# A change to a kernel

A Trainium2 kernel in raw Bass. Each change is traced through the code before it is run; then its result is given, and at the end why.

## The inputs

The reference program's inputs, by name, type and shape:

~~~text
dense_ctx: float32 [1024, 16]
ids: int32 [1024, 32]
tbl_0: float32 [1250, 64]
tbl_1: float32 [12500, 64]
tbl_2: float32 [12500, 64]
tbl_3: float32 [125000, 64]
tbl_4: float32 [125000, 64]
tbl_5: float32 [12500, 64]
tbl_6: float32 [125000, 64]
tbl_7: float32 [1250, 64]
tbl_8: float32 [1000, 64]
tbl_9: float32 [12500, 64]
tbl_10: float32 [1000, 64]
tbl_11: float32 [12500, 64]
tbl_12: float32 [1250, 64]
tbl_13: float32 [1000, 64]
tbl_14: float32 [12500, 64]
tbl_15: float32 [1250, 64]
tbl_16: float32 [1000, 64]
tbl_17: float32 [12500, 64]
tbl_18: float32 [1000, 64]
tbl_19: float32 [1250, 64]
tbl_20: float32 [1250, 64]
tbl_21: float32 [1000, 64]
tbl_22: float32 [1000, 64]
tbl_23: float32 [12500, 64]
tbl_24: float32 [1000, 64]
tbl_25: float32 [1250, 64]
tbl_26: float32 [1250, 64]
tbl_27: float32 [1250, 64]
tbl_28: float32 [1000, 64]
tbl_29: float32 [1000, 64]
tbl_30: float32 [1000, 64]
tbl_31: float32 [1000, 64]
W_top1: float32 [208, 512]
b_top1: float32 [512]
W_top2: float32 [512, 256]
b_top2: float32 [256]
W_top3: float32 [256, 1]
L0_rec_W1: float32 [128, 1024]
L0_rec_b1: float32 [128]
L0_rec_W2: float32 [128, 2048]
L0_rec_b2: float32 [128]
~~~

## The kernel

This version passes the check below.

~~~python
import concourse.bass as bass
from concourse import mybir
from contextlib import ExitStack
B = 1024
F = 32
D = 64
O = 128
H = 64
DENSE = 16
HID1, HID2 = 512, 256
M1, M2 = HID1 // 128, HID2 // 128
P = 128
CB = 8
N = CB * D
CHUNKS = B // CB
PAIRS = CHUNKS // 2
BT = B // P
GS = P // F
PAIR_GATHERS = 2 * CB // GS
ROW = B * D + 1024
SH = P // F
HALF = F // 2
REM = 2 * HALF
K1 = HALF // SH
K2 = F // SH - K1
A2 = H // F
T_NEAR = A2 * K1
T_DMA = 2
T_FAR = T_NEAR + K2
T_SPLIT = T_FAR + 1
T_WHOLE = T_NEAR + A2 * K2 - T_SPLIT
U = 6
def build_dlrm(nc, a):
    fp32 = mybir.dt.float32
    fp32r = mybir.dt.float32r
    i32 = mybir.dt.int32
    ALU = mybir.AluOpType
    ACT = mybir.ActivationFunctionType
    ctx = ExitStack()
    with ctx:
        def sb(name, shape, dt=fp32):
            return ctx.enter_context(nc.sbuf_tensor(name, shape, dt))
        def ps(name, shape):
            return ctx.enter_context(nc.psum_tensor(name, shape, fp32))
        def sem(name):
            return ctx.enter_context(nc.semaphore(name))
        emb = nc.dram_tensor("emb_rows", [2 * F, ROW], fp32, kind="Internal")
        ids_n = sb("ids_n", [PAIRS, GS, PAIR_GATHERS, F], i32)
        ids_f = sb("ids_f", [PAIRS, PAIR_GATHERS, F * GS])
        table_row = sb("table_row", [P, 1])
        idx_all = sb("idx_all", [P, PAIR_GATHERS, PAIRS], i32)
        gathered = [sb(f"gathered_{s}", [P, PAIR_GATHERS, D]) for s in range(3)]
        ident = sb("ident", [P, P])
        bias1 = sb("bias1", [P, 1])
        bias2 = sb("bias2", [P, 1])
        w1T = sb("w1T", [P, K1, O])
        w1remT = sb("w1remT", [3 * REM, 2, O], fp32r)
        w2T = sb("w2T", [P, T_WHOLE, O])
        w2hi = sb("w2hi", [P, T_SPLIT, O], fp32r)
        w2lo = sb("w2lo", [P, T_SPLIT, O], fp32r)
        w16hi = sb("w16hi", [P, HALF], fp32r)
        h0 = [sb(f"h0_{s}", [P, N]) for s in range(2)]
        near = [sb(f"near_{s}", [P, K1, N]) for s in range(3)]
        far = [sb(f"far_{s}", [P, K2, N]) for s in range(2)]
        rem_b = sb("rem_b", [HALF * GS, PAIR_GATHERS, D])
        rem_prod = sb("rem_prod", [HALF * GS, PAIR_GATHERS * D])
        rem_hi = sb("rem_hi", [HALF * GS, PAIR_GATHERS * D], fp32r)
        rem_lo = sb("rem_lo", [HALF * GS, PAIR_GATHERS * D], fp32r)
        rem_parts = [sb(f"rem_parts_{s}", [3 * REM, N], fp32r) for s in range(2)]
        prod1 = sb("prod1", [P, K1, N])
        x1 = sb("x1", [P, N])
        x1rep = sb("x1rep", [P, A2, N])
        pnear = sb("pnear", [P, A2, K1, N])
        pfar = sb("pfar", [P, A2, K2, N])
        phi = sb("phi", [P, T_SPLIT, N], fp32r)
        plo = sb("plo", [P, T_SPLIT, N], fp32r)
        sums1 = sb("sums1", [P, B])
        z1 = sb("z1", [P, B])
        z2 = sb("z2", [P, B])
        dense_n = sb("dense_n", [P, BT, DENSE])
        wt1a = sb("wt1a", [P, HID1])
        wt1b = sb("wt1b", [P, HID1])
        wt2 = sb("wt2", [P, HID1 // P, HID2])
        wt3 = sb("wt3", [P, HID2 // P])
        bt1 = sb("bt1", [P, HID1 // P])
        bt2 = sb("bt2", [P, HID2 // P])
        y = sb("y", [1, B])
        acc1 = [ps(f"acc1_{s}", [P, N]) for s in range(2)]
        acc2 = [ps(f"acc2_{s}", [P, N]) for s in range(2)]
        x1p = [ps(f"x1p_{s}", [P, A2 * N]) for s in range(2)]
        tp = [x1p[1][:, h * N:(h + 1) * N] for h in range(2)]
        top_acc = [acc1[0], acc1[1], x1p[0][:, 0:N], x1p[0][:, N:2 * N]]
        w1n = near[2][:, 0:2, :].rearrange("o a n -> o (a n)")
        w1rem = [near[2][:, 2, 3 * REM * u:3 * REM * (u + 1)] for u in range(2)]
        w2n = far[1][:, :, :].rearrange("o a n -> o (a n)")
        w1wide = prod1[:, :, :].rearrange("o a n -> o (a n)")
        w2wide = pnear[:, :, :, :].rearrange("o a k n -> o (a k n)")
        w2staged = pfar[:, 0, :, :]
        w1staged = pfar[:, 1, 0, :]
        hid1 = [near[2][:, :, :], near[0][:, :, :]]
        hid2 = [prod1[:, 2 * h:2 * h + 2, :] for h in range(2)]
        w1_in = sem("w1_in")
        w2_in = sem("w2_in")
        small_in = sem("small_in")
        top_in = sem("top_in")
        ids_in = sem("ids_in")
        ids_float = sem("ids_float")
        ids_turned = sem("ids_turned")
        idx_all_ready = sem("idx_all_ready")
        lookups_begun = sem("lookups_begun")
        rows_gathered = [sem(f"rows_gathered_{s}") for s in range(3)]
        emb_stored = sem("emb_stored")
        top_zero = sem("top_zero")
        ident_zero = sem("ident_zero")
        ident_ready = sem("ident_ready")
        w1_step = sem("w1_step")
        w1_staged = sem("w1_staged")
        w1_second = sem("w1_second")
        w2_wide = sem("w2_wide")
        w2_second = sem("w2_second")
        far_staged = sem("far_staged")
        near_staged = sem("near_staged")
        part_hi = sem("part_hi")
        p1_first = sem("p1_first")
        tp_filled = sem("tp_filled")
        tp_copied = sem("tp_copied")
        near_in = [sem(f"near_in_{s}") for s in range(3)]
        far_in = [sem(f"far_in_{s}") for s in range(2)]
        x1rep_in = sem("x1rep_in")
        x1p_ready = sem("x1p_ready")
        rem_b_in = sem("rem_b_in")
        rem_in = sem("rem_in")
        rem_prod_ready = sem("rem_prod_ready")
        rem_hi_ready = sem("rem_hi_ready")
        rem_lo_ready = sem("rem_lo_ready")
        stores_begun = sem("stores_begun")
        copies_begun = sem("copies_begun")
        p1_ready = sem("p1_ready")
        pnear_ready = sem("pnear_ready")
        pfar_ready = sem("pfar_ready")
        hi_dma_ready = sem("hi_dma_ready")
        minus_ready = sem("minus_ready")
        lo_begun = sem("lo_begun")
        lo_dma_in = sem("lo_dma_in")
        lo_dma_used = sem("lo_dma_used")
        sums1_copied = sem("sums1_copied")
        hi_near_ready = sem("hi_near_ready")
        hi_far_ready = sem("hi_far_ready")
        lo_near_ready = sem("lo_near_ready")
        lo_far_ready = sem("lo_far_ready")
        hi_near_used = sem("hi_near_used")
        far_used = sem("far_used")
        lo_used = sem("lo_used")
        acc1_ready = sem("acc1_ready")
        acc2_ready = sem("acc2_ready")
        z1_ready = sem("z1_ready")
        z2_ready = sem("z2_ready")
        dense_placed = sem("dense_placed")
        top_mm = sem("top_mm")
        top_ready = sem("top_ready")
        y_mm = sem("y_mm")
        y_ready = sem("y_ready")
        y_stored = sem("y_stored")
        GATHERS = 16 * PAIR_GATHERS
        STORES = 16 * 2
        LOADS = 16 * (1 + K1)
        SMALL_DMAS = 3
        TOP_DMAS = 7
        def diagonals(wide, shift, row0=0):
            base = wide[:, 64 * row0 + shift:64 * row0 + shift + 1]
            return bass.AP(base.tensor, base.offset, [list(base.ap[0]), [SH, K1], [65, F], [1, SH]])
        def in_tiles(staged):
            return staged.rearrange("o (k i q) -> o k i q", k=K1, i=F)
        def columns(staged):
            return [staged[:, k * P:(k + 1) * P] for k in range(K1)]
        def flat(t):
            return t.rearrange("p k o -> p (k o)")
        W1_TURN = (columns(w1staged), P)
        REM_TURN = (w1rem, 3 * REM)
        FAR_TURNS = [(columns(w2staged[:, h, :]), P) for h in range(A2)]
        NEAR_TURNS = [(columns(w2staged[:, A2 + h, :]), P) for h in range(A2)]
        DENSE_TURNS = [([dense_n[:, 4 * h + t, :] for t in range(4)], DENSE) for h in range(2)]
        N_TURNS = 2 + len(FAR_TURNS) + len(NEAR_TURNS) + len(DENSE_TURNS)
        TOP_ORDER = [*range(0, M1), *range(2 * M1, 2 * M1 + M2), *range(M1, 2 * M1), *range(2 * M1 + M2, 2 * M1 + 2 * M2)]
        TOP_ACC = {n: top_acc[t % len(top_acc)] for t, n in enumerate(TOP_ORDER)}
        PARTS = [range(T_FAR, T_SPLIT), range(0, K1), range(K1, T_NEAR), range(T_NEAR, T_FAR)]
        def all_steps(step):
            for c in range(CHUNKS):
                step(c, c // U, c % U, c)
        def within(at, ahead):
            return at is None or at + ahead < CHUNKS
        def begun(at):
            return at is None or at > 0
        def store_copy(eng, f0, pair, s):
            dst = bass.AP(emb, f0 * ROW + pair * (2 * N), [[ROW, F], [PAIR_GATHERS * D, GS], [1, PAIR_GATHERS * D]])
            eng.dma_start(dst, gathered[s][:, :, :]).then_inc(emb_stored, 16)
        def load_h0(eng, col, s2, s3):
            eng.dma_start(h0[s2][:, :], bass.AP(emb, col, [[ROW, F], [0, SH], [1, N]])).then_inc(near_in[s3], 16)
        def load_near_tiles(eng, col, s3, ks):
            for k in ks:
                src = bass.AP(emb, SH * k * ROW + col, [[ROW, F], [ROW, SH], [1, N]])
                eng.dma_start(near[s3][:, k, :], src).then_inc(near_in[s3], 16)
        def load_near(eng, col, s2, s3):
            load_h0(eng, col, s2, s3)
            load_near_tiles(eng, col, s3, range(K1))
        def replicate_x1(eng, halves):
            for h in halves:
                src = x1[F * h:F * (h + 1), :].unsqueeze(1).to_broadcast([F, SH, N])
                eng.dma_start(x1rep[:, h, :], src).then_inc(x1rep_in, 16)
        block = ctx.enter_context(nc.Block())
        @block.gpsimd
        def _(pool):
            nc.gpsimd.memset(ident[:, :], 0.0).then_inc(ident_zero, 1)
            pool.wait_ge(ident_zero, 1)
            nc.gpsimd.affine_select(out=ident[:, :], in_=ident[:, :], compare_op=ALU.not_equal, fill=1.0,
                                    base=0, pattern=[[-1, P]], channel_multiplier=1).then_inc(ident_ready, 1)
            nc.gpsimd.memset(wt1a[0:H, :], 0.0)
            nc.gpsimd.memset(z1[0:H, :], 0.0).then_inc(top_zero, 1)
            pool.wait_ge(idx_all_ready, 1)
            def gather(g, pair, s):
                nc.gpsimd.indirect_dma_start(
                    out=gathered[s][:, g, :], out_offset=None, in_=a["tables"],
                    in_offset=bass.IndirectOffsetOnAxis(ap=idx_all[:, g, pair:pair + 1], axis=0)).then_inc(rows_gathered[s], 16)
            def remainder_products(pair, s):
                pool.wait_ge(rem_b_in, 16 * pair + 16)
                if pair:
                    pool.wait_ge(rem_lo_ready, pair)
                nc.gpsimd.tensor_tensor(rem_prod[:, :], gathered[s][0:HALF * GS, :, :].rearrange("p g d -> p (g d)"),
                                        rem_b[:, :, :].rearrange("p g d -> p (g d)"), ALU.mult).then_inc(rem_prod_ready, 1)
            def low_parts(c):
                pool.wait_ge(minus_ready, c + 1)
                pool.sem_inc(lo_begun, 1)
                nc.gpsimd.dma_start(plo[:, 0:T_DMA, :], pnear[:, 0, 0:T_DMA, :], accum_op=ALU.add
                                    ).then_inc(lo_dma_in, 16)
            for pair in range(3):
                for g in range(PAIR_GATHERS):
                    gather(g, pair, pair)
                pool.sem_inc(lookups_begun, 1)
            def remainder_low(pair):
                pool.wait_ge(rem_hi_ready, pair + 1)
                nc.gpsimd.tensor_tensor(rem_lo[:, :], rem_prod[:, :], rem_hi[:, :].bitcast(fp32),
                                        ALU.subtract).then_inc(rem_lo_ready, 1)
            def step(c, turn, u, at):
                pair, odd = turn * (U // 2) + u // 2, u % 2
                if not odd and begun(at) and within(at, 2):
                    remainder_low(pair + 1)
                if within(at, 2):
                    pool.wait_ge(acc1_ready, c + 2)
                    pool.wait_ge(near_in[(u + 2) % 3], LOADS * (turn * (U // 3)) + LOADS * ((u + 2) // 3 + 1))
                    nc.gpsimd.tensor_tensor(prod1[:, :, :], near[(u + 2) % 3][:, :, :],
                                            h0[odd][:, :].unsqueeze(1).to_broadcast([P, K1, N]), ALU.mult
                                            ).then_inc(p1_ready, 1)
                low_parts(c)
                if odd and within(at, 3):
                    remainder_products(pair + 2, (u // 2 + 2) % 3)
                if within(at, 7 - odd):
                    if not odd:
                        if at == 0:
                            pool.wait_ge(p1_ready, 3)
                        pool.wait_ge(emb_stored, STORES * pair + STORES)
                        pool.wait_ge(rem_prod_ready, pair + 1)
                    for g in range(2 * odd, 2 * odd + 2):
                        gather(g, pair + 3, u // 2)
            for pair in range(2):
                remainder_products(pair, pair)
                remainder_low(pair)
            all_steps(step)
        @block.sync
        def _(sp):
            sp.dma_start(ids_n[:, :, :, :], a["ids"].rearrange("(r q g) f -> r q g f", q=GS, g=PAIR_GATHERS)
                         ).then_inc(ids_in, 16)
            sp.dma_start(table_row[:, :], a["table_rows"]).then_inc(ids_in, 16)
            sp.dma_start(w1n, a["L0_rec_W1"]).then_inc(w1_in, 16)
            sp.dma_start(w2n, a["L0_rec_W2"]).then_inc(w2_in, 16)
            sp.dma_start(bias1[:, :], a["L0_rec_b1"].rearrange("(p one) -> p one", one=1)).then_inc(small_in, 16)
            sp.dma_start(bias2[:, :], a["L0_rec_b2"].rearrange("(p one) -> p one", one=1)).then_inc(small_in, 16)
            sp.dma_start(dense_n[:, :, :], a["dense_ctx"].rearrange("(t p) c -> p t c", p=P)).then_inc(small_in, 16)
            def load_far(col, s):
                for k in range(K2):
                    src = bass.AP(emb, SH * (K1 + k) * ROW + col, [[ROW, F], [ROW, SH], [1, N]])
                    sp.dma_start(far[s][:, k, :], src).then_inc(far_in[s], 16)
            def move_upper(pair, s):
                if pair:
                    sp.wait_ge(rem_prod_ready, pair)
                sp.dma_start(rem_b[:, :, :], gathered[s][HALF * GS:F * GS, :, :]).then_inc(rem_b_in, 16)
            def place_remainder(pair):
                sp.wait_ge(rem_lo_ready, pair + 1)
                if pair >= 2:
                    sp.wait_ge(acc1_ready, 2 * pair - 2)
                for b, part in enumerate((rem_hi, rem_hi, rem_lo)):
                    home = rem_parts[pair % 2][b * REM:(b + 1) * REM, :].rearrange("r (w n) -> r w n", w=2)
                    sp.dma_start(home.bitcast(fp32), part[:, :].bitcast(fp32)).then_inc(rem_in, 16)
            def store_rows(pair, s, fills):
                sp.wait_ge(rows_gathered[s], GATHERS * fills)
                sp.sem_inc(stores_begun, 1)
                for f0 in (0, F):
                    store_copy(sp, f0, pair, s)
            sp.wait_ge(rows_gathered[0], GATHERS)
            store_copy(sp, 0, 0, 0)
            move_upper(0, 0)
            sp.wait_ge(emb_stored, STORES)
            load_h0(sp, 0, 0, 0)
            load_near_tiles(sp, 0, 0, range(0, K1 // 2))
            load_near(sp, N, 1, 1)
            store_rows(1, 1, 1)
            move_upper(1, 1)
            place_remainder(0)
            load_far(0, 0)
            sp.wait_ge(emb_stored, 2 * STORES)
            sp.wait_ge(z1_ready, 1)
            replicate_x1(sp, [0])
            place_remainder(1)
            sp.wait_ge(tp_copied, 2)
            sp.wait_ge(p1_ready, 1)
            load_near(sp, 2 * N, 0, 2)
            sp.wait_ge(w2_wide, 1)
            sp.wait_ge(w2_second, 1)
            load_far(N, 1)
            def load_top():
                sp.wait_ge(top_zero, 1)
                sp.dma_start(wt1a[0:DENSE, :], a["W_top1"][2 * O - H:2 * O - H + DENSE, :]).then_inc(top_in, 16)
                sp.dma_start(wt1a[H:P, :], a["W_top1"][0:O - H, :]).then_inc(top_in, 16)
                sp.dma_start(wt1b[:, :], a["W_top1"][O - H:2 * O - H, :]).then_inc(top_in, 16)
                sp.dma_start(wt2[:, :, :], a["W_top2"].rearrange("(k p) n -> p k n", p=P)).then_inc(top_in, 16)
                with nc.allow_non_contiguous_dma(reason="short columns of biases"):
                    sp.dma_start(wt3[:, :], a["W_top3"].rearrange("(k p) one -> p (k one)", p=P)).then_inc(top_in, 16)
                    sp.dma_start(bt1[:, :], a["b_top1"].rearrange("(k p) -> p k", p=P)).then_inc(top_in, 16)
                    sp.dma_start(bt2[:, :], a["b_top2"].rearrange("(k p) -> p k", p=P)).then_inc(top_in, 16)
            def step(c, turn, u, at):
                pair, odd = turn * (U // 2) + u // 2, u % 2
                if within(at, 1):
                    sp.wait_ge(z1_ready, c + 2)
                    sp.sem_inc(copies_begun, 1)
                    sp.wait_ge(x1p_ready, c + 1)
                    replicate_x1(sp, range(A2))
                if within(at, 3):
                    sp.wait_ge(pnear_ready, c + 1)
                    sp.wait_ge(p1_ready, c + 2)
                    if odd:
                        sp.wait_ge(emb_stored, STORES * (pair + 3))
                    load_near(sp, (c + 3) * N, 1 - odd, u % 3)
                if not odd and begun(at) and within(at, 2):
                    place_remainder(pair + 1)
                if not odd and within(at, 5):
                    store_rows(pair + 2, (u // 2 + 2) % 3, turn + (u // 2 + 2) // 3 + 1)
                    move_upper(pair + 2, (u // 2 + 2) % 3)
                if within(at, 2):
                    sp.wait_ge(pfar_ready, c + 1)
                    load_far((c + 2) * N, odd)
                if at == 3:
                    load_top()
            all_steps(step)
            sp.wait_ge(y_ready, 2)
            sp.dma_start(a["out"].rearrange("b one -> one b"), y[:, :]).then_inc(y_stored, 16)
            sp.wait_ge(y_stored, 16)
        @block.vector
        def _(dve):
            dve.wait_ge(ids_in, 32)
            nc.vector.tensor_copy(ids_f[:, :, :].rearrange("r g (f q) -> r g f q", q=GS),
                                  ids_n[:, :, :, :].rearrange("r q g f -> r g f q")).then_inc(ids_float, 1)
            dve.wait_ge(ids_turned, 1)
            nc.vector.tensor_scalar(idx_all[:, :, :], tp[0][:, 0:PAIR_GATHERS * PAIRS].rearrange(
                "p (g r) -> p g r", g=PAIR_GATHERS), table_row[:, :], None, ALU.add).then_inc(idx_all_ready, 1)
            dve.wait_ge(w1_in, 16)
            dve.wait_ge(lookups_begun, 1)
            w1im = w1n.rearrange("o (i m) -> o i m", i=F)
            w1mi = w1n.rearrange("o (m i) -> o i m", i=F)
            wide1 = w1wide.rearrange("o (i m) -> o i m", m=2 * F)
            nc.vector.tensor_tensor(wide1[:, :, 0:F], w1im, w1mi, ALU.add)
            nc.vector.tensor_tensor(wide1[:, :, F:2 * F], w1im, w1mi, ALU.add)
            for u in range(2):
                last = nc.vector.memset(w1rem[u], 0.0)
            last.then_inc(w1_step, 1)
            dve.wait_ge(w1_step, 1)
            nc.vector.tensor_copy(w1wide[:, 0:65 * (F - 1) + 1:65], w1n[:, 0:(F + 1) * (F - 1) + 1:F + 1]).then_inc(w1_step, 1)
            w16 = w1wide[:, HALF:HALF + 65 * (HALF - 1) + 1:65]
            nc.vector.tensor_copy(w16hi[:, :], w16).then_inc(w1_step, 1)
            dve.wait_ge(w1_step, 3)
            nc.vector.tensor_copy(in_tiles(w1staged), diagonals(w1wide, 0)).then_inc(w1_staged, 1)
            for u in range(2):
                hi0, lo1, hi2 = (w1rem[u][:, b * REM + u:(b + 1) * REM:2] for b in range(3))
                nc.vector.tensor_copy(hi0, w16hi[:, :].bitcast(fp32))
                nc.vector.tensor_tensor(lo1, w16, w16hi[:, :].bitcast(fp32), ALU.subtract)
                last = nc.vector.tensor_copy(hi2, w16hi[:, :].bitcast(fp32))
            last.then_inc(w1_second, 1)
            dve.wait_ge(w2_in, 16)
            wide2 = w2wide.rearrange("o (h m) -> o h m", m=2 * F)
            nc.vector.tensor_copy(wide2[:, :, 0:F], w2n.rearrange("o (h m) -> o h m", m=F)).then_inc(w2_wide, 1)
            dve.wait_ge(w2_wide, 1)
            dve.wait_ge(w2_second, 1)
            for h in range(A2):
                last = nc.vector.tensor_copy(in_tiles(w2staged[:, h, :]), diagonals(w2wide, SH * K1, F * h))
            last.then_inc(far_staged, 1)
            dve.wait_ge(tp_filled, 1)
            nc.vector.tensor_copy(flat(w1T[:, :, :]), tp[0][:, 0:K1 * P]).then_inc(tp_copied, 1)
            dve.wait_ge(tp_filled, 2)
            nc.vector.tensor_copy(flat(w1remT[:, :, :]), tp[1][0:3 * REM, 0:2 * P]).then_inc(tp_copied, 1)
            dve.wait_ge(top_zero, 1)
            for h in range(2):
                dve.wait_ge(tp_filled, 3 + h)
                nc.vector.tensor_copy(z1[0:DENSE, h * N:(h + 1) * N], tp[h][0:DENSE, :]).then_inc(tp_copied, 1)
            def low_weights(n):
                tiles = PARTS[n]
                hi, lo = (flat(w[:, tiles.start:tiles.stop, :]) for w in (w2hi, w2lo))
                dve.wait_ge(part_hi, n + 1)
                nc.vector.tensor_tensor(lo, tp[n % 2][:, 0:len(tiles) * O], hi.bitcast(fp32), ALU.subtract).then_inc(tp_copied, 1)
            def products1(s, ks):
                return nc.vector.tensor_tensor(prod1[:, ks, :], near[s][:, ks, :],
                                               h0[s][:, :].unsqueeze(1).to_broadcast([P, len(range(K1)[ks]), N]), ALU.mult)
            dve.wait_ge(near_in[0], LOADS)
            products1(0, slice(0, K1 // 2)).then_inc(p1_first, 1)
            products1(0, slice(K1 // 2, K1)).then_inc(p1_ready, 1)
            dve.wait_ge(tp_filled, 5)
            dve.wait_ge(part_hi, 1)
            nc.vector.tensor_copy(flat(w2T[:, :, :]), tp[0][:, len(PARTS[0]) * O:K2 * O])
            low_weights(0)
            low_weights(1)
            dve.wait_ge(acc1_ready, 1)
            dve.wait_ge(near_in[1], LOADS)
            products1(1, slice(0, K1)).then_inc(p1_ready, 1)
            for n in range(2, len(PARTS)):
                low_weights(n)
            def products2(out, h0part, s, k):
                return nc.vector.tensor_tensor(
                    out, h0part.unsqueeze(1).to_broadcast([P, A2, k, N]),
                    x1p[s][:, :].rearrange("p (a n) -> p a n", a=A2).unsqueeze(2).to_broadcast([P, A2, k, N]), ALU.mult)
            def low(parts, whole):
                return nc.vector.tensor_tensor(plo[:, parts, :], whole, phi[:, parts, :].bitcast(fp32), ALU.subtract)
            def step(c, turn, u, at):
                odd = u % 2
                dve.wait_ge(x1p_ready, c + 1)
                dve.wait_ge(near_in[u % 3], LOADS * (turn * (U // 3)) + LOADS * (u // 3 + 1))
                if begun(at):
                    dve.wait_ge(lo_near_ready, c)
                    dve.wait_ge(hi_dma_ready, c)
                    dve.wait_ge(lo_dma_in, 16 * c)
                products2(pnear[:, :, :, :], near[u % 3][:, :, :], odd, K1).then_inc(pnear_ready, 1)
                dve.wait_ge(far_in[odd], 16 * K2 * (turn * (U // 2)) + 16 * K2 * (u // 2 + 1))
                if begun(at):
                    dve.wait_ge(lo_far_ready, c)
                    dve.wait_ge(far_used, c)
                products2(pfar[:, :, :, :], far[odd][:, :, :], odd, K2).then_inc(pfar_ready, 1)
                dve.wait_ge(hi_near_ready, c + 1)
                if begun(at):
                    dve.wait_ge(lo_used, c)
                low(slice(T_DMA, T_NEAR), pnear[:, :, :, :].rearrange("p a k n -> p (a k) n")[:, T_DMA:T_NEAR, :]).then_inc(lo_near_ready, 1)
                dve.wait_ge(hi_far_ready, c + 1)
                low(slice(T_NEAR, T_SPLIT), pfar[:, :, :, :].rearrange("p a k n -> p (a k) n")[:, 0:T_SPLIT - T_NEAR, :]
                    ).then_inc(lo_far_ready, 1)
                if at in (CHUNKS - 2, CHUNKS - 1):
                    half = slice(0, B // 2) if at == CHUNKS - 2 else slice(B // 2, B)
                    dve.wait_ge(z1_ready, at + 1)
                    nc.vector.tensor_copy(z1[H:P, half], sums1[H:P, half]).then_inc(sums1_copied, 1)
            all_steps(step)
        @block.tensor
        def _(pe):
            pe.wait_ge(ident_ready, 1)
            pe.wait_ge(ids_float, 1)
            for g in range(PAIR_GATHERS):
                mm = nc.tensor.transpose(tp[0][:, g * PAIRS:(g + 1) * PAIRS], ids_f[:, g, :],
                                         ident[0:PAIRS, 0:PAIRS])
            mm.then_inc(ids_turned, 1)
            pe.wait_ge(idx_all_ready, 1)
            def turn(n, sources, rows):
                if n >= 2:
                    pe.wait_ge(tp_copied, n - 1)
                for k, src in enumerate(sources):
                    mm = nc.tensor.transpose(tp[n % 2][0:rows, k * P:(k + 1) * P], src, ident[:, :])
                mm.then_inc(tp_filled, 1)
            pe.wait_ge(w1_staged, 1)
            turn(0, *W1_TURN)
            pe.wait_ge(w1_second, 1)
            turn(1, *REM_TURN)
            def top1(n):
                h, m = n // M1, n % M1
                cols, mc, acc = slice(h * N, (h + 1) * N), slice(m * P, (m + 1) * P), TOP_ACC[n]
                nc.tensor.matmul(acc[:, :], wt1a[:, mc], z1[:, cols], start=True, stop=False)
                nc.tensor.matmul(acc[:, :], wt1b[:, mc], z2[:, cols], start=False, stop=True).then_inc(top_mm, 1)
            pe.wait_ge(small_in, 16 * SMALL_DMAS)
            for h in range(2):
                turn(2 + h, *DENSE_TURNS[h])
            pe.wait_ge(far_staged, 1)
            turn(4, *FAR_TURNS[1])
            pe.wait_ge(near_staged, 1)
            turn(5, *NEAR_TURNS[0])
            def keep_running(count):
                for _ in range(count):
                    nc.tensor.matmul(acc2[1][:, :], w1T[:, 0, :], flat(w1T[:, 0:N // O, :]), start=True, stop=True)
            def tiles1(s, ks):
                for k in ks:
                    nc.tensor.matmul(acc1[s][:, :], w1T[:, k, :], prod1[:, k, :], start=(k == 0), stop=False)
            def remainder1(s, pair):
                nc.tensor.matmul(acc1[s][:, :], w1remT[:, s, :], rem_parts[pair % 2][:, :],
                                 start=False, stop=True).then_inc(acc1_ready, 1)
            def layer1(s, pair):
                tiles1(s, range(K1))
                remainder1(s, pair)
            def high(s, parts):
                for t in parts:
                    nc.tensor.matmul(acc2[s][:, :], w2lo[:, t, :], phi[:, t, :], start=(t == T_DMA), stop=False)
                    mm = nc.tensor.matmul(acc2[s][:, :], w2hi[:, t, :], phi[:, t, :], start=False, stop=(t == T_SPLIT - 1))
                return mm
            def low(s, parts):
                for t in parts:
                    mm = nc.tensor.matmul(acc2[s][:, :], w2hi[:, t, :], plo[:, t, :], start=False, stop=False)
                return mm
            def whole(s):
                for k in range(T_WHOLE):
                    mm = nc.tensor.matmul(acc2[s][:, :], w2T[:, k, :], pfar[:, 1, K2 - T_WHOLE + k, :], start=False, stop=False)
                return mm
            keep_running(2)
            pe.wait_ge(p1_first, 1)
            tiles1(0, range(0, K1 // 2))
            pe.wait_ge(p1_ready, 1)
            tiles1(0, range(K1 // 2, K1))
            pe.wait_ge(rem_in, 48)
            remainder1(0, 0)
            turn(6, *NEAR_TURNS[1])
            turn(7, *FAR_TURNS[0])
            pe.wait_ge(p1_ready, 2)
            layer1(1, 0)
            pe.wait_ge(x1p_ready, 1)
            keep_running(4)
            pe.wait_ge(pnear_ready, 1)
            keep_running(4)
            def step(c, turn, u, at):
                pair, odd = turn * (U // 2) + u // 2, u % 2
                pe.wait_ge(hi_near_ready, c + 1)
                if at is None or at >= 2:
                    pe.wait_ge(z2_ready, c - 1)
                high(odd, range(T_DMA, T_NEAR))
                if within(at, 2):
                    pe.wait_ge(p1_ready, c + 3)
                    pe.wait_ge(rem_in, 48 * (pair + 2))
                    pe.wait_ge(z1_ready, c + 1)
                    layer1(odd, pair + 1)
                elif at == CHUNKS - 2:
                    pe.wait_ge(top_in, 16 * TOP_DMAS)
                    pe.wait_ge(tp_copied, N_TURNS)
                    pe.wait_ge(z1_ready, CHUNKS - 1)
                else:
                    pe.wait_ge(z1_ready, CHUNKS)
                    pe.wait_ge(sums1_copied, 1)
                    top1(0)
                    top1(1)
                    pe.wait_ge(pfar_ready, CHUNKS - 1)
                    top1(2)
                    top1(3)
                pe.wait_ge(hi_dma_ready, c + 1)
                high(odd, range(0, T_DMA)).then_inc(hi_near_used, 1)
                pe.wait_ge(pfar_ready, c + 1)
                whole(odd).then_inc(far_used, 1)
                pe.wait_ge(lo_dma_in, 16 * c + 16)
                low(odd, range(0, T_DMA)).then_inc(lo_dma_used, 1)
                pe.wait_ge(lo_near_ready, c + 1)
                low(odd, range(T_DMA, T_NEAR))
                pe.wait_ge(lo_far_ready, c + 1)
                low(odd, range(T_NEAR, T_SPLIT)).then_inc(lo_used, 1)
                pe.wait_ge(hi_far_ready, c + 1)
                high(odd, range(T_NEAR, T_SPLIT)).then_inc(acc2_ready, 1)
            all_steps(step)
            def top_done(n):
                first = (n - 2 * M1) // M2 * M1 + M1 - 1 if n >= 2 * M1 else None
                free = TOP_ORDER.index(n) - len(top_acc) + 1
                return free if first is None else max(free, TOP_ORDER.index(first) + 1)
            def top2(h):
                for m in range(M2):
                    n = 2 * M1 + h * M2 + m
                    pe.wait_ge(top_ready, top_done(n))
                    for k in range(M1):
                        mm = nc.tensor.matmul(TOP_ACC[n][:, :], wt2[:, k, m * P:(m + 1) * P],
                                              hid1[h][:, k, :], start=(k == 0), stop=(k == M1 - 1))
                    mm.then_inc(top_mm, 1)
            def top3(h):
                pe.wait_ge(top_ready, TOP_ORDER.index(2 * M1 + h * M2 + M2 - 1) + 1)
                for k in range(M2):
                    mm = nc.tensor.matmul(acc2[h][0:1, :], wt3[:, k:k + 1], hid2[h][:, k, :],
                                          start=(k == 0), stop=(k == M2 - 1))
                mm.then_inc(y_mm, 1)
            top2(0)
            pe.wait_ge(z2_ready, CHUNKS)
            pe.wait_ge(sums1_copied, 2)
            for n in range(M1, 2 * M1):
                pe.wait_ge(top_ready, top_done(n))
                top1(n)
            top3(0)
            top2(1)
            top3(1)
        @block.scalar
        def _(act):
            def relu_sums(out, acc, bias, z, c, ready):
                for b in range(CB):
                    cols = slice(b * D, (b + 1) * D)
                    ins = nc.scalar.activation(out[:, cols], acc[:, cols], ACT.Relu, bias=bias[:, :],
                                               accum_out=z[:, bass.ds(c * CB + b, 1)])
                ins.then_inc(ready, 1)
            def layer1(c, s):
                relu_sums(x1, acc1[s], bias1, sums1, c, z1_ready)
            def layer2(c, s):
                act.wait_ge(acc2_ready, c + 1)
                relu_sums(acc2[s], acc2[s], bias2, z2, c, z2_ready)
            def remainder_hi(pair):
                act.wait_ge(rem_prod_ready, pair + 1)
                if pair:
                    act.wait_ge(rem_in, 48 * pair)
                nc.scalar.copy(rem_hi[:, :], rem_prod[:, :]).then_inc(rem_hi_ready, 1)
            act.wait_ge(ident_ready, 1)
            nc.scalar.activation(y[0:1, 0:1], ident[0:1, 0:1], ACT.Relu)
            act.wait_ge(w2_in, 16)
            nc.scalar.copy(w2wide.rearrange("o (h m) -> o h m", m=2 * F)[:, :, F:2 * F],
                           w2n.rearrange("o (h m) -> o h m", m=F)).then_inc(w2_second, 1)
            def high_weights(n):
                tiles = PARTS[n]
                act.wait_ge(tp_filled, 5 + n)
                nc.scalar.copy(flat(w2hi[:, tiles.start:tiles.stop, :]), tp[n % 2][:, 0:len(tiles) * O]).then_inc(part_hi, 1)
            act.wait_ge(rows_gathered[0], GATHERS)
            store_copy(nc.scalar, F, 0, 0)
            act.wait_ge(emb_stored, STORES)
            load_near_tiles(nc.scalar, 0, 0, range(K1 // 2, K1))
            remainder_hi(0)
            act.wait_ge(w2_second, 1)
            act.wait_ge(w2_wide, 1)
            for h in range(A2):
                last = nc.scalar.copy(in_tiles(w2staged[:, A2 + h, :]), diagonals(w2wide, 0, F * h))
            last.then_inc(near_staged, 1)
            high_weights(0)
            high_weights(1)
            remainder_hi(1)
            act.wait_ge(small_in, 16 * SMALL_DMAS)
            act.wait_ge(acc1_ready, 1)
            layer1(0, 0)
            act.wait_ge(z1_ready, 1)
            replicate_x1(nc.scalar, [1])
            for n in range(2, len(PARTS)):
                high_weights(n)
            def copy_x1rep(s):
                nc.scalar.copy(x1p[s][:, :], x1rep[:, :, :].rearrange("p a n -> p (a n)")).then_inc(x1p_ready, 1)
            act.wait_ge(x1rep_in, 16 * A2)
            copy_x1rep(0)
            def top_relu(n):
                second, h, m = n >= 2 * M1, *divmod(n % (2 * M1), M2 if n >= 2 * M1 else M1)
                act.wait_ge(top_mm, TOP_ORDER.index(n) + 1)
                nc.scalar.activation((hid2 if second else hid1)[h][:, m, :], TOP_ACC[n][:, :], ACT.Relu,
                                     bias=(bt2 if second else bt1)[:, m:m + 1]).then_inc(top_ready, 1)
            def step(c, turn, u, at):
                pair, odd = turn * (U // 2) + u // 2, u % 2
                if within(at, 1):
                    act.wait_ge(acc1_ready, c + 2)
                    act.wait_ge(x1rep_in, 16 * A2 * c + 16 * A2)
                    layer1(c + 1, 1 - odd)
                act.wait_ge(pnear_ready, c + 1)
                if begun(at):
                    act.wait_ge(hi_near_used, c)
                products = pnear[:, :, :, :].rearrange("p a k n -> p (a k) n")
                if begun(at):
                    act.wait_ge(lo_dma_used, c)
                nc.scalar.activation(plo[:, 0:T_DMA, :], products[:, 0:T_DMA, :], ACT.Copy, scale=-1.0).then_inc(minus_ready, 1)
                nc.scalar.copy(phi[:, T_DMA:T_NEAR, :], products[:, T_DMA:T_NEAR, :]).then_inc(hi_near_ready, 1)
                act.wait_ge(pfar_ready, c + 1)
                if begun(at):
                    act.wait_ge(acc2_ready, c)
                nc.scalar.copy(phi[:, T_NEAR:T_SPLIT, :], pfar[:, :, :, :].rearrange("p a k n -> p (a k) n")[:, 0:T_SPLIT - T_NEAR, :]).then_inc(hi_far_ready, 1)
                if within(at, 1):
                    act.wait_ge(x1rep_in, 16 * A2 * c + 32 * A2)
                    if begun(at):
                        act.wait_ge(pfar_ready, c)
                    else:
                        act.wait_ge(tp_copied, N_TURNS)
                    copy_x1rep(1 - odd)
                nc.scalar.copy(phi[:, 0:T_DMA, :], products[:, 0:T_DMA, :]).then_inc(hi_dma_ready, 1)
                if odd and within(at, 3):
                    remainder_hi(pair + 2)
                if at == CHUNKS - 1:
                    for n in TOP_ORDER[0:M1]:
                        top_relu(n)
                if begun(at):
                    layer2(c - 1, 1 - odd)
            all_steps(step)
            layer2(CHUNKS - 1, 1)
            for n in TOP_ORDER[M1:]:
                top_relu(n)
            for h in range(2):
                act.wait_ge(y_mm, h + 1)
                nc.scalar.copy(y[0:1, h * N:(h + 1) * N], acc2[h][0:1, :]).then_inc(y_ready, 1)
def kernel(**inputs):
    import numpy as _np
    import concourse.bacc as _bacc
    from concourse import mybir as _mybir
    from concourse.bass_utils import run_bass_kernel_spmd as _run
    nc = _bacc.Bacc("TRN2", target_bir_lowering=False, num_devices=1)
    tables = [_np.asarray(inputs.pop(f"tbl_{f}")) for f in range(F)]
    first_row = _np.cumsum([0] + [t.shape[0] for t in tables[:-1]])
    inputs["tables"] = _np.concatenate(tables, axis=0)
    inputs["table_rows"] = _np.repeat(first_row.astype(_np.float32), GS)[:, None]
    arrays, aps = {}, {}
    for name, value in inputs.items():
        v = _np.ascontiguousarray(value)
        arrays[f"in_{name}"] = v
        aps[name] = nc.dram_tensor(f"in_{name}", v.shape, _mybir.dt.from_np(v.dtype), kind="ExternalInput").ap()
    aps["out"] = nc.dram_tensor("out_y", (B, 1), _mybir.dt.float32, kind="ExternalOutput").ap()
    build_dlrm(nc, aps)
    r = _run(nc, [arrays], core_ids=[0])
    return r.results[0]["out_y"]
~~~

## The check

Each version is built for the chip and then run in the instruction-level simulator with its race detector on. The run must end, and the outputs must be finite and agree with the reference within bounds. A version can fail by a data race, a semaphore race, a deadlock, NaN or inf, wrong values, a read of memory that it has not written, or a refusal by the build. The simulator fills memory that was never written with NaN and refuses most reads of bytes that still belong to an earlier tile. The race detector takes semaphore waits and drains, with what follows from them, as order. Queue order serves between TensorE's matmuls and transposes, except in the row-tile case below; on another engine it does not order a compute instruction's write after an earlier compute instruction's read, whatever the distance. It also counts as data races, when nothing orders them, two engines on one PSUM bank and 32-partition quadrant, reads included; two matmuls from different row tiles of one tiling mode into one bank and quadrant; and two Pool instructions in which different Q7 cores both read or both write the same 16 partitions, the cores being counted from each operand's start partition. A wait on an engine's compute instruction covers its earlier compute instructions. Most reads of SBUF or PSUM bytes last written under another tensor's name are refused, padding included.

## Change 1, to the kernel above

~~~diff
--- before.py
+++ after.py
@@ -73,7 +73,8 @@
         pnear = sb("pnear", [P, A2, K1, N])
         pfar = sb("pfar", [P, A2, K2, N])
         phi = sb("phi", [P, T_SPLIT, N], fp32r)
-        plo = sb("plo", [P, T_SPLIT, N], fp32r)
+        plo = sb("plo", [P, T_SPLIT - T_DMA, N], fp32r)
+        plo_dma = [sb(f"plo_dma_{s}", [P, T_DMA, N], fp32r) for s in range(2)]
         sums1 = sb("sums1", [P, B])
         z1 = sb("z1", [P, B])
         z2 = sb("z2", [P, B])
@@ -107,7 +108,6 @@
         ids_float = sem("ids_float")
         ids_turned = sem("ids_turned")
         idx_all_ready = sem("idx_all_ready")
-        lookups_begun = sem("lookups_begun")
         rows_gathered = [sem(f"rows_gathered_{s}") for s in range(3)]
         emb_stored = sem("emb_stored")
         top_zero = sem("top_zero")
@@ -149,6 +149,8 @@
         lo_near_ready = sem("lo_near_ready")
         lo_far_ready = sem("lo_far_ready")
         hi_near_used = sem("hi_near_used")
+        hi_dma_used = sem("hi_dma_used")
+        x1_early = sem("x1_early")
         far_used = sem("far_used")
         lo_used = sem("lo_used")
         acc1_ready = sem("acc1_ready")
@@ -230,12 +232,8 @@
             def low_parts(c):
                 pool.wait_ge(minus_ready, c + 1)
                 pool.sem_inc(lo_begun, 1)
-                nc.gpsimd.dma_start(plo[:, 0:T_DMA, :], pnear[:, 0, 0:T_DMA, :], accum_op=ALU.add
+                nc.gpsimd.dma_start(plo_dma[c % 2][:, :, :], pnear[:, 0, 0:T_DMA, :], accum_op=ALU.add
                                     ).then_inc(lo_dma_in, 16)
-            for pair in range(3):
-                for g in range(PAIR_GATHERS):
-                    gather(g, pair, pair)
-                pool.sem_inc(lookups_begun, 1)
             def remainder_low(pair):
                 pool.wait_ge(rem_hi_ready, pair + 1)
                 nc.gpsimd.tensor_tensor(rem_lo[:, :], rem_prod[:, :], rem_hi[:, :].bitcast(fp32),
@@ -262,8 +260,16 @@
                     for g in range(2 * odd, 2 * odd + 2):
                         gather(g, pair + 3, u // 2)
             for pair in range(2):
-                remainder_products(pair, pair)
-                remainder_low(pair)
+                for g in range(PAIR_GATHERS):
+                    gather(g, pair, pair)
+            remainder_products(0, 0)
+            for g in range(2):
+                gather(g, 2, 2)
+            remainder_low(0)
+            for g in range(2, PAIR_GATHERS):
+                gather(g, 2, 2)
+            remainder_products(1, 1)
+            remainder_low(1)
             all_steps(step)
         @block.sync
         def _(sp):
@@ -307,9 +313,9 @@
             place_remainder(0)
             load_far(0, 0)
             sp.wait_ge(emb_stored, 2 * STORES)
-            sp.wait_ge(z1_ready, 1)
+            sp.wait_ge(x1_early, 1)
             replicate_x1(sp, [0])
-            place_remainder(1)
+            sp.wait_ge(x1rep_in, 16 * A2)
             sp.wait_ge(tp_copied, 2)
             sp.wait_ge(p1_ready, 1)
             load_near(sp, 2 * N, 0, 2)
@@ -328,19 +334,22 @@
                     sp.dma_start(bt2[:, :], a["b_top2"].rearrange("(k p) -> p k", p=P)).then_inc(top_in, 16)
             def step(c, turn, u, at):
                 pair, odd = turn * (U // 2) + u // 2, u % 2
+                if not odd and within(at, 2):
+                    place_remainder(pair + 1)
                 if within(at, 1):
-                    sp.wait_ge(z1_ready, c + 2)
-                    sp.sem_inc(copies_begun, 1)
+                    if at == 0:
+                        sp.wait_ge(x1_early, 2)
+                        sp.wait_ge(pnear_ready, 2)
+                    else:
+                        sp.wait_ge(z1_ready, c + 2)
                     sp.wait_ge(x1p_ready, c + 1)
                     replicate_x1(sp, range(A2))
                 if within(at, 3):
-                    sp.wait_ge(pnear_ready, c + 1)
+                    sp.wait_ge(pnear_ready, 2 * c + 2)
                     sp.wait_ge(p1_ready, c + 2)
                     if odd:
                         sp.wait_ge(emb_stored, STORES * (pair + 3))
                     load_near(sp, (c + 3) * N, 1 - odd, u % 3)
-                if not odd and begun(at) and within(at, 2):
-                    place_remainder(pair + 1)
                 if not odd and within(at, 5):
                     store_rows(pair + 2, (u // 2 + 2) % 3, turn + (u // 2 + 2) // 3 + 1)
                     move_upper(pair + 2, (u // 2 + 2) % 3)
@@ -362,7 +371,7 @@
             nc.vector.tensor_scalar(idx_all[:, :, :], tp[0][:, 0:PAIR_GATHERS * PAIRS].rearrange(
                 "p (g r) -> p g r", g=PAIR_GATHERS), table_row[:, :], None, ALU.add).then_inc(idx_all_ready, 1)
             dve.wait_ge(w1_in, 16)
-            dve.wait_ge(lookups_begun, 1)
+            dve.wait_ge(rows_gathered[0], GATHERS - 16)
             w1im = w1n.rearrange("o (i m) -> o i m", i=F)
             w1mi = w1n.rearrange("o (m i) -> o i m", i=F)
             wide1 = w1wide.rearrange("o (i m) -> o i m", m=2 * F)
@@ -424,28 +433,38 @@
                 return nc.vector.tensor_tensor(
                     out, h0part.unsqueeze(1).to_broadcast([P, A2, k, N]),
                     x1p[s][:, :].rearrange("p (a n) -> p a n", a=A2).unsqueeze(2).to_broadcast([P, A2, k, N]), ALU.mult)
-            def low(parts, whole):
-                return nc.vector.tensor_tensor(plo[:, parts, :], whole, phi[:, parts, :].bitcast(fp32), ALU.subtract)
+            def near_half(c, u, a):
+                factor = x1rep[:, a, :] if c == 0 else x1p[c % 2][:, a * N:(a + 1) * N]
+                return nc.vector.tensor_tensor(pnear[:, a, :, :], near[u % 3][:, :, :],
+                                               factor.unsqueeze(1).to_broadcast([P, K1, N]), ALU.mult)
+            def low(t0, t1, whole):
+                return nc.vector.tensor_tensor(plo[:, t0 - T_DMA:t1 - T_DMA, :], whole, phi[:, t0:t1, :].bitcast(fp32), ALU.subtract)
             def step(c, turn, u, at):
                 odd = u % 2
-                dve.wait_ge(x1p_ready, c + 1)
+                if at == 0:
+                    dve.wait_ge(x1rep_in, 16 * A2)
+                else:
+                    dve.wait_ge(x1p_ready, c + 1)
                 dve.wait_ge(near_in[u % 3], LOADS * (turn * (U // 3)) + LOADS * (u // 3 + 1))
                 if begun(at):
                     dve.wait_ge(lo_near_ready, c)
                     dve.wait_ge(hi_dma_ready, c)
                     dve.wait_ge(lo_dma_in, 16 * c)
-                products2(pnear[:, :, :, :], near[u % 3][:, :, :], odd, K1).then_inc(pnear_ready, 1)
+                for a in range(A2):
+                    near_half(c, u, a).then_inc(pnear_ready, 1)
+                if at == 0:
+                    dve.wait_ge(x1p_ready, 1)
                 dve.wait_ge(far_in[odd], 16 * K2 * (turn * (U // 2)) + 16 * K2 * (u // 2 + 1))
                 if begun(at):
                     dve.wait_ge(lo_far_ready, c)
                     dve.wait_ge(far_used, c)
                 products2(pfar[:, :, :, :], far[odd][:, :, :], odd, K2).then_inc(pfar_ready, 1)
-                dve.wait_ge(hi_near_ready, c + 1)
+                dve.wait_ge(hi_near_ready, 2 * c + 2)
                 if begun(at):
                     dve.wait_ge(lo_used, c)
-                low(slice(T_DMA, T_NEAR), pnear[:, :, :, :].rearrange("p a k n -> p (a k) n")[:, T_DMA:T_NEAR, :]).then_inc(lo_near_ready, 1)
+                low(T_DMA, T_NEAR, pnear[:, :, :, :].rearrange("p a k n -> p (a k) n")[:, T_DMA:T_NEAR, :]).then_inc(lo_near_ready, 1)
                 dve.wait_ge(hi_far_ready, c + 1)
-                low(slice(T_NEAR, T_SPLIT), pfar[:, :, :, :].rearrange("p a k n -> p (a k) n")[:, 0:T_SPLIT - T_NEAR, :]
+                low(T_NEAR, T_SPLIT, pfar[:, :, :, :].rearrange("p a k n -> p (a k) n")[:, 0:T_SPLIT - T_NEAR, :]
                     ).then_inc(lo_far_ready, 1)
                 if at in (CHUNKS - 2, CHUNKS - 1):
                     half = slice(0, B // 2) if at == CHUNKS - 2 else slice(B // 2, B)
@@ -502,7 +521,8 @@
                 return mm
             def low(s, parts):
                 for t in parts:
-                    mm = nc.tensor.matmul(acc2[s][:, :], w2hi[:, t, :], plo[:, t, :], start=False, stop=False)
+                    part = plo_dma[s][:, t, :] if t < T_DMA else plo[:, t - T_DMA, :]
+                    mm = nc.tensor.matmul(acc2[s][:, :], w2hi[:, t, :], part, start=False, stop=False)
                 return mm
             def whole(s):
                 for k in range(T_WHOLE):
@@ -519,16 +539,22 @@
             turn(7, *FAR_TURNS[0])
             pe.wait_ge(p1_ready, 2)
             layer1(1, 0)
-            pe.wait_ge(x1p_ready, 1)
-            keep_running(4)
+            keep_running(2)
             pe.wait_ge(pnear_ready, 1)
-            keep_running(4)
+            keep_running(2)
             def step(c, turn, u, at):
                 pair, odd = turn * (U // 2) + u // 2, u % 2
-                pe.wait_ge(hi_near_ready, c + 1)
+                pe.wait_ge(hi_near_ready, 2 * c + 1)
                 if at is None or at >= 2:
                     pe.wait_ge(z2_ready, c - 1)
-                high(odd, range(T_DMA, T_NEAR))
+                high(odd, range(T_DMA, K1))
+                pe.wait_ge(hi_near_ready, 2 * c + 2)
+                high(odd, range(K1, T_NEAR)).then_inc(hi_near_used, 1)
+                if at == 0:
+                    pe.wait_ge(hi_dma_ready, 1)
+                    high(odd, range(0, T_DMA)).then_inc(hi_dma_used, 1)
+                    pe.wait_ge(pfar_ready, 1)
+                    whole(odd).then_inc(far_used, 1)
                 if within(at, 2):
                     pe.wait_ge(p1_ready, c + 3)
                     pe.wait_ge(rem_in, 48 * (pair + 2))
@@ -546,14 +572,15 @@
                     pe.wait_ge(pfar_ready, CHUNKS - 1)
                     top1(2)
                     top1(3)
-                pe.wait_ge(hi_dma_ready, c + 1)
-                high(odd, range(0, T_DMA)).then_inc(hi_near_used, 1)
-                pe.wait_ge(pfar_ready, c + 1)
-                whole(odd).then_inc(far_used, 1)
+                if begun(at):
+                    pe.wait_ge(pfar_ready, c + 1)
+                    whole(odd).then_inc(far_used, 1)
+                    pe.wait_ge(hi_dma_ready, c + 1)
+                    high(odd, range(0, T_DMA)).then_inc(hi_dma_used, 1)
+                pe.wait_ge(lo_near_ready, c + 1)
+                low(odd, range(T_DMA, T_NEAR))
                 pe.wait_ge(lo_dma_in, 16 * c + 16)
                 low(odd, range(0, T_DMA)).then_inc(lo_dma_used, 1)
-                pe.wait_ge(lo_near_ready, c + 1)
-                low(odd, range(T_DMA, T_NEAR))
                 pe.wait_ge(lo_far_ready, c + 1)
                 low(odd, range(T_NEAR, T_SPLIT)).then_inc(lo_used, 1)
                 pe.wait_ge(hi_far_ready, c + 1)
@@ -596,6 +623,10 @@
                 ins.then_inc(ready, 1)
             def layer1(c, s):
                 relu_sums(x1, acc1[s], bias1, sums1, c, z1_ready)
+            def early_x1(s):
+                nc.scalar.activation(x1[0:H, :], acc1[s][0:H, :], ACT.Relu, bias=bias1[0:H, :]).then_inc(x1_early, 1)
+            def late_sums(c, s):
+                relu_sums(acc1[s], acc1[s], bias1, sums1, c, z1_ready)
             def layer2(c, s):
                 act.wait_ge(acc2_ready, c + 1)
                 relu_sums(acc2[s], acc2[s], bias2, z2, c, z2_ready)
@@ -625,14 +656,15 @@
             last.then_inc(near_staged, 1)
             high_weights(0)
             high_weights(1)
-            remainder_hi(1)
             act.wait_ge(small_in, 16 * SMALL_DMAS)
             act.wait_ge(acc1_ready, 1)
-            layer1(0, 0)
-            act.wait_ge(z1_ready, 1)
+            early_x1(0)
+            act.wait_ge(x1_early, 1)
             replicate_x1(nc.scalar, [1])
             for n in range(2, len(PARTS)):
                 high_weights(n)
+            late_sums(0, 0)
+            remainder_hi(1)
             def copy_x1rep(s):
                 nc.scalar.copy(x1p[s][:, :], x1rep[:, :, :].rearrange("p a n -> p (a n)")).then_inc(x1p_ready, 1)
             act.wait_ge(x1rep_in, 16 * A2)
@@ -647,15 +679,23 @@
                 if within(at, 1):
                     act.wait_ge(acc1_ready, c + 2)
                     act.wait_ge(x1rep_in, 16 * A2 * c + 16 * A2)
-                    layer1(c + 1, 1 - odd)
-                act.wait_ge(pnear_ready, c + 1)
+                    if at == 0:
+                        early_x1(1)
+                    else:
+                        layer1(c + 1, 1 - odd)
+                act.wait_ge(pnear_ready, 2 * c + 1)
+                products = pnear[:, :, :, :].rearrange("p a k n -> p (a k) n")
+                if c >= 2:
+                    act.wait_ge(lo_dma_used, c - 1)
+                nc.scalar.activation(plo_dma[odd][:, :, :], products[:, 0:T_DMA, :], ACT.Copy, scale=-1.0).then_inc(minus_ready, 1)
                 if begun(at):
                     act.wait_ge(hi_near_used, c)
-                products = pnear[:, :, :, :].rearrange("p a k n -> p (a k) n")
+                nc.scalar.copy(phi[:, T_DMA:K1, :], products[:, T_DMA:K1, :]).then_inc(hi_near_ready, 1)
+                act.wait_ge(pnear_ready, 2 * c + 2)
+                nc.scalar.copy(phi[:, K1:T_NEAR, :], products[:, K1:T_NEAR, :]).then_inc(hi_near_ready, 1)
                 if begun(at):
-                    act.wait_ge(lo_dma_used, c)
-                nc.scalar.activation(plo[:, 0:T_DMA, :], products[:, 0:T_DMA, :], ACT.Copy, scale=-1.0).then_inc(minus_ready, 1)
-                nc.scalar.copy(phi[:, T_DMA:T_NEAR, :], products[:, T_DMA:T_NEAR, :]).then_inc(hi_near_ready, 1)
+                    act.wait_ge(hi_dma_used, c)
+                nc.scalar.copy(phi[:, 0:T_DMA, :], products[:, 0:T_DMA, :]).then_inc(hi_dma_ready, 1)
                 act.wait_ge(pfar_ready, c + 1)
                 if begun(at):
                     act.wait_ge(acc2_ready, c)
@@ -667,7 +707,8 @@
                     else:
                         act.wait_ge(tp_copied, N_TURNS)
                     copy_x1rep(1 - odd)
-                nc.scalar.copy(phi[:, 0:T_DMA, :], products[:, 0:T_DMA, :]).then_inc(hi_dma_ready, 1)
+                if at == 0:
+                    late_sums(1, 1)
                 if odd and within(at, 3):
                     remainder_hi(pair + 2)
                 if at == CHUNKS - 1:
~~~

### Trace

1. Hunks in order.
 - `plo` shrinks to `T_SPLIT - T_DMA` tiles. `plo_dma[2]` is new.
 - `lookups_begun` goes. `hi_dma_used` and `x1_early` come.
 - Pool: the accumulate DMA targets `plo_dma[c % 2]`, and the first gathers are interleaved with the remainder work.
 - SP: `x1_early` replaces `z1_ready` early, `place_remainder(1)` moves into step 0, a wait on `x1rep_in` is added, and `pnear_ready` counts by two.
 - DVE: waits `rows_gathered[0] >= GATHERS - 16`. The near products are split in two, and chunk 0 reads `x1rep`.
 - PE: `high` is split, and the `hi_dma`, `whole` and `low` parts are reordered.
 - ACT: `early_x1`, `late_sums`, a reordered step and `remainder_hi(1)` later.

2. Constants. SH=4, K1=4, K2=4, A2=2, T_NEAR=8, T_FAR=12, T_SPLIT=13, T_WHOLE=3, PAIR_GATHERS=4, GATHERS=64, STORES=32, PAIRS=64, CHUNKS=128.

3. Space in bytes per partition.
 - ids, table, idx and gathered 8196; ident and biases 520; w1T, w1remT and w2T 4608; w2hi and w2lo 13312; w16hi 64.
 - h0 4096, near 24576, far 16384, rem buffers 4096, rem_parts 4096, prod1 8192, x1 2048, x1rep 4096.
 - pnear and pfar 32768, phi 26624, plo 22528, plo_dma 8192, sums1/z1/z2 12288, dense_n 512, top weights 8224, y 4096.
 - Sum 209516. The usable space that the Trainium skill gives on its SBUF page is about 208 KiB, so about 3,300 remain and small padding fits.

4. `plo_dma` reuse. ACT at chunk c writes slot `odd` after `lo_dma_used >= c - 1`. That count is reached after PE's `low` of chunk c-2, which itself waited `lo_dma_in` 16(c-1). At c=2 the value is 1 and at c=127 it is 126. Pool's DMA waits `minus_ready` c+1. Both accesses to each slot are ordered. Indices `t - T_DMA` run 0..10 in an 11-tile `plo`.

5. `phi`.
 - Tiles 2..7 are rewritten after `hi_near_used >= c`, which PE raises on the last `high(K1..T_NEAR)`. DVE's read of them is covered, since `pnear_ready` 2c+1 comes after DVE's `lo_near_ready >= c`.
 - Tiles 0..1 wait for `hi_dma_used >= c`.
 - Tiles 8..12 wait for `acc2_ready >= c`, and DVE's read by `lo_far_ready` c before `pfar_ready` c+1.

6. `pnear` overwrite at c. DVE waits `lo_near_ready` c, `hi_dma_ready` c and `lo_dma_in` 16c. `hi_dma_ready` is now raised after the minus and both near copies in ACT's order, so it covers all ACT readers. Tiles 0..3 belong to a=0, which is ready at 2c+1; tiles 4..7 are ready at 2c+2.

7. `x1rep` at chunk 0. DVE waits `x1rep_in` 32 and reads `x1rep`. SP overwrites it in step 0 only after `pnear_ready` 2 and `x1p_ready` 1, which covers both readers. The pfar product waits `x1p_ready` 1 before reading `x1p[0]`. `copy_x1rep(1)` waits `tp_copied` 8; the increments are 1+1+2+4=8.

8. Is `late_sums` writing `acc1` after `early_x1` read it on the same engine ordered? For s=0 ACT waits `x1_early` 1 itself. For s=1 SP waits `x1_early` 2 before the replicate, and ACT waits `x1rep_in` 64 before `copy_x1rep(1)`, ahead of `late_sums(1, 1)`. PE's reuse of `acc1[0]` in step 0 waits `z1_ready` 1, and of `acc1[1]` in step 1 waits `z1_ready` 2. Both pairs are closed, bank conflicts included.

9. `x1`. `early_x1(1)` waits `x1rep_in` 32, which both replicates give. `layer1(2, 0)` waits 64. Only rows 0..63 are replicated, and these are the rows `early_x1` writes.

10. Remainders.
 - ACT `remainder_hi(1)` waits `rem_prod_ready` 2 and `rem_in` 48. Pool reaches product 1 after `rem_lo_ready` 1 and `rem_b_in` 32.
 - `place_remainder(1)` then follows `rem_lo_ready` 2, so its increments come after 48.
 - The moved `place_remainder(2)` needs `rem_lo_ready` 3, behind ACT's `rem_in` 96, and `acc1_ready` 2, which frees `rem_parts[0]`.
 - Every `rem_in` wait is met by one set of increments.

11. Deadlock over the first trips.
 - PE reaches acc1 count 1 through `rem_in` 48, then turns 6 and 7, then `p1_ready` 2.
 - ACT runs early x1, high weights 2 and 3, `late_sums(0, 0)`, `remainder_hi(1)` and the x1p copy.
 - In step 0 PE needs `hi_near_ready` 2, `hi_dma_ready` 1, `pfar_ready` 1, `p1_ready` 3 and `rem_in` 96. None waits on PE's later work.
 - SP at an even c>=2 blocks on `rem_lo_ready` pair+2, produced by ACT's and Pool's step c-1 plus the start of Pool's step c, none of which needs SP's step c.
 - At the last trips `within(at, 2)` drops placement and layer 1 on both sides. No cycle appears.

12. The replaced wait. Pool issues `gather(g, 0, 0)` for g=0..3, each with `.then_inc(rows_gathered[s], 16)`, with nothing waited for between them. DVE now has `dve.wait_ge(rows_gathered[0], GATHERS - 16)`, a threshold of 48 out of 64. Which increments meet it? Gathers 0,1,2 give 48, but so do 0,1,3 or 0,2,3, or partial completions of all four. The Trainium skill's DMA page says two DMAs through one queue are not ordered in completion, and that with several DMAs on one semaphore an intermediate count does not say which landed.

13. Does some line order the fourth increment behind the wait? Pool issues gather 3 straight after gather 2. The gathers follow `idx_all_ready` 1, raised before the DVE wait, but no wait separates them from it. Several other DMA waits take the total of what may be in flight: `rows_gathered[0], GATHERS` on SP and ACT, `near_in` at LOADS, `x1rep_in` at 32, `rem_in` at 48. The earlier code had `lookups_begun`, raised by Pool's sequencer alone. This wait is met by different increments, the form of a semaphore race.

14. Data harm of step 12: DVE afterwards touches `w1n` (closed by `w1_in` 16), `prod1` and `w1rem`, not `gathered`, so no bytes are misread. The fault is purely in the semaphore.

15. Weighing. All buffer reuses, including the riskiest, DVE's read of `x1rep` at chunk 0 closed by SP's `sp.wait_ge(pnear_ready, 2)`, are ordered. Values and space hold. The partial threshold of 48 over four unordered DMAs is met early on every schedule. The forecast is a semaphore race at that wait, with doubt only over whether the checker treats one Pool queue's completions as ordered.

Verdict before the run: it fails with a semaphore race (chance of passing: 40 in 100).

### Result

The version failed with a semaphore race.

~~~text
SemaphoreRace: DVE (I-4865) waits for semaphore $108 rows_gathered_0 >= 48, which can be met by Pool (I-62) (incremented it to 16), Pool (I-65) (incremented it to 32), Pool (I-68) (incremented it to 48) and also by Pool (I-65) (incremented it to 32), Pool (I-68) (incremented it to 48), Pool (I-71) (incremented it to 64): on hardware the wait may pass after either.
~~~

## Trying a fix

Steps 12 and 13 found it: DVE's `GATHERS - 16` is the message's 48, and Pool's four gathers (I-62, I-65, I-68, I-71) reach 64, so either set of three meets it. The repair counts all four, as the waits on `rows_gathered[0]` on SP and ACT already do.

~~~diff
--- before.py
+++ after.py
@@ -372,5 +372,5 @@
                 "p (g r) -> p g r", g=PAIR_GATHERS), table_row[:, :], None, ALU.add).then_inc(idx_all_ready, 1)
             dve.wait_ge(w1_in, 16)
-            dve.wait_ge(rows_gathered[0], GATHERS - 16)
+            dve.wait_ge(rows_gathered[0], GATHERS)
             w1im = w1n.rearrange("o (i m) -> o i m", i=F)
             w1mi = w1n.rearrange("o (m i) -> o i m", i=F)
~~~

At 64 all four gathers of pair 0 are needed. The next increments of `rows_gathered[0]` are those of pair 3, behind `emb_stored`, whose stores follow waits for the same 64, so they cannot replace a counted one. Pool issues the four gathers needing nothing further from DVE, so no cycle arises, and no space is added. The remaining risk is a second fault hidden by the first, in the reordered steps; the early chunks and last trips look ordered. Chance of passing: 88 in 100.

The patched version passed the check.

The pass confirms that the wait for the full `GATHERS` removes the race and that this run of the check met no second fault; the patched version was not run on a chip. The patch cures the fault and keeps the removal of `lookups_begun`. It gives up letting DVE's first weight sums begin while one gather of pair 0 is in flight. No hunk was tested alone, and the code shows no other place to mend.

## Why change 1 failed

The deciding rule is the message's: a wait may not be one that different increments can meet, whatever the code after it reads. It comes from the check's semaphore-race rule. Before the change, `pool.sem_inc(lookups_begun, 1)` protected these lines: Pool's sequencer alone raised it, in order, and the wait for 1 said nothing of landed rows. Passing early would change timing alone; a chip was not run.

The trace in hindsight. The forecast of a semaphore race was right, and steps 12 and 13 decided it. Step 14 rightly found that no bytes depend on the wait.

Step 15 is false in "is met early on every schedule". DVE may reach the wait only once the count is 64. The fault needs only that different sets of increments can meet 48.

Recounts hold: 209516 bytes, about 3,300 left, eight `tp_copied` increments, `rem_in` 96 and `x1rep_in` 64. The result settles the closing doubt: the checker does not take completions of gathers on the Pool queue as ordered. The patched version keeps the `plo_dma`, `x1_early` and `phi` changes and passes, which agrees with steps 4 to 11.

To carry over. When a wait used for pacing is moved onto a DMA semaphore, list every DMA that may be in flight on it: a threshold below their total can be met by different increments, even if no data depends on it, unless each increment left out is ordered after the wait or after the increments that the wait counts.
